# A change to a kernel

A Trainium2 kernel in raw Bass for eight cores. Each change is traced through the code before it is run; then its result is given, and at the end why.

## The inputs

From the reference program:

~~~python
kernel_name = 'mk_sandwich_d2_jaxref_1024_06e271'
~~~

The reference program's inputs, by name, type and shape, before any split over the cores:

~~~text
L0_attn_x: float32 [8, 2048, 1024]
L0_attn_W_qkv: float32 [1024, 3072]
L0_attn_b_qkv: float32 [3072]
L0_attn_W_vconv: float32 [1024, 3]
L0_ffn_W1: float32 [4096, 1024]
L0_ffn_b1: float32 [4096]
L0_ffn_W2: float32 [1024, 4096]
L0_ffn_b2: float32 [1024]
L1_attn_basis: float32 [1024, 256]
L1_attn_q_coeffs: float32 [256, 256]
L1_attn_k_coeffs: float32 [256, 256]
L1_attn_v_coeffs: float32 [256, 256]
L1_attn_o_coeffs: float32 [256, 256]
L1_attn_decay_logit: float32 []
L1_attn_out_scale: float32 []
L1_ffn_ln1_w: float32 [1024]
L1_ffn_ln1_b: float32 [1024]
L1_ffn_ln2_w: float32 [1024]
L1_ffn_ln2_b: float32 [1024]
L1_ffn_smha_sim: float32 [1024, 8]
L1_ffn_smha_gates: float32 [8]
L1_ffn_q_proj: float32 [8, 1024, 128]
L1_ffn_k_proj: float32 [8, 1024, 128]
L1_ffn_v_proj: float32 [8, 1024, 128]
L1_ffn_o_proj: float32 [8, 128, 1024]
L1_ffn_moe_sim: float32 [1024, 8]
L1_ffn_moe_gates: float32 [8]
L1_ffn_w1: float32 [8, 1024, 1024]
L1_ffn_w2: float32 [8, 1024, 1024]
~~~

## The kernel

This version passes the check below. Parts that the changes do not touch are left out, as marked.

~~~python
import numpy as np
from contextlib import ExitStack
import concourse.bass as bass
import concourse.mybir as mybir
from concourse.bass_utils import run_bass_kernel_spmd
F32 = mybir.dt.float32
BF16 = mybir.dt.bfloat16
AF = mybir.ActivationFunctionType
ALU = mybir.AluOpType
AX = mybir.AxisListType
T = 2048
D = 1024
NT = T // 128
ND = D // 128
EPS = 1e-5
# ... lines 16 to 20 left out
WS = REG5 + 32768
# ... lines 22 to 57 left out
    def link(self, ins):
        self.n += 1
        ins.then_inc(self.sem, 1)
        self.eng.wait_ge(self.sem, self.n)
def build():
# ... lines 63 to 75 left out
    def ps(scope, name, shape, dtype):
        return scope.enter_context(nc.psum_tensor(name, shape, dtype))
    idbf = sb("idbf", [128, 128], BF16)
# ... lines 79 to 90 left out
    mhalf = sb("mhalf", [128, 16], F32)
    bst = sb("bst", [128, 4 * 12], F32)
    mvY, mvA, mvO, mvX, mvH, mvF = [sb("mv" + c, [128, 32], F32) for c in "YAOXHF"]
    rY, rA, rO, rX, r14, rH, rF = [sb("rs" + c, [128, 16], F32) for c in ("Y", "A", "O", "X", "N", "H", "F")]
    nmY, nmA, nmO, nm14, nmH, nmF = [sb("nm" + c, [128, 16], F32) for c in ("Y", "A", "O", "N", "H", "F")]
    pt4 = sb("pt4", [128, 16], F32)
# ... lines 97 to 166 left out
    tmd = [at("tmd%d" % k, [128, D], BF16, REG3 + 24576 + 2048 * k) for k in range(2)]
# ... lines 168 to 173 left out
    rfm = [at("rfm%d" % k, [128, 256], BF16, WS + 10240 + 512 * k) for k in range(4)]
# ... lines 175 to 192 left out
    with ExitStack() as z:
        ps_tr = [ps(z, "ps_tr%d" % k, [128, 1024], BF16) for k in range(2)]
        ps_qkv = [ps(z, "ps_qkv%d" % k, [128, 512], F32) for k in range(3)]
        ps_ct = [ps(z, "ps_ct%d" % k, [128, 1024], BF16) for k in range(2)]
        ps_k = ps(z, "ps_k", [128, 64], F32)
    with ExitStack() as z:
        ps_s = ps(z, "ps_s", [128, 2048], F32)
        with ExitStack() as y:
            ps_at = ps(y, "ps_at", [128, 1024], BF16)
        with ExitStack() as y:
            ps_b0 = ps(y, "ps_b0", [128, 512], F32)
            ps_o = ps(y, "ps_o", [128, 1024], F32)
            ps_n2 = ps(y, "ps_n2", [128, 1024], BF16)
    with ExitStack() as z:
        ps_h = [ps(z, "ps_h%d" % k, [128, 512], F32) for k in range(4)]
        ps_y = [ps(z, "ps_y%d" % k, [128, 512], F32) for k in range(3)]
        with ExitStack() as y:
            ps_w = ps(y, "ps_w", [128, 1024], BF16)
        with ExitStack() as y:
            ps_wf = ps(y, "ps_wf", [128, 512], F32)
# ... lines 213 to 221 stand in the diff
                ps_sbf = ps(x, "ps_sbf", [128, 512], F32)
            with ExitStack() as x:
                ps_sab = ps(x, "ps_sab", [128, 1024], BF16)
                ps_sbb = ps(x, "ps_sbb", [128, 1024], BF16)
# ... lines 226 to 230 left out
        ps_ng = ps_sbf[:, 256:392]
    with ExitStack() as z:
        ps_S = ps(z, "ps_S", [128, 2048], F32)
        ps_T = ps(z, "ps_T", [128, 1024], BF16)
        ps_om = ps(z, "ps_om", [128, 1024], F32)
        ps_ag = ps(z, "ps_ag", [128, 512], F32)
    with ExitStack() as z:
        ps_i5 = [ps(z, "ps_i5%s" % nm, [128, 1024], F32) for nm in "ab"]
        ps_m5 = [ps(z, "ps_m5%d" % k, [128, 512], F32) for k in range(4)]
# ... lines 240 to 262 left out
    s_yvar, s_yr, s_x2y = [sem(n) for n in ("y_var", "y_rstd", "x2_made")]
# ... lines 264 to 270 left out
    s_pft, s_pfe, s_dh, s_hu, s_hb, s_q1, s_q1e, s_qd = [
        sem(n) for n in ("pf_transposed", "pf_ready", "state_psum", "state_updated", "state_ready", "q_psum",
                         "q_ready", "q_decayed")]
    s_st, s_ste, s_rr, s_re, s_lo, s_m4, s_r4, s_x3, s_x3st = [
        sem(n) for n in ("st_psum", "st_ready", "r_psum", "r_ready", "l1out_psum", "l1out_stats", "l1out_rstd",
                         "x3_made", "x3_stored")]
    s_m5, s_r5, s_ap5, s_t5, s_e5, s_ng, s_nge, s_gr, s_gx, s_gy, s_rw = [
        sem(n) for n in ("x3_stats", "n1_rstd", "n1_applied", "n1_transposed", "n1_ready", "gate_psum",
# ... lines 279 to 301 left out
    def tile_view(tl, fc, half):
        return bass.AP(tl, half * 8 * D + fc * 128, [[NT * D, 128], [D, 8], [1, 128]])
    def fm_view(tl, i):
        return bass.AP(tl, i * 128, [[ND * T, 128], [T, ND], [1, 128]])
# ... lines 306 to 313 left out
    def grid4(tl, base):
        return bass.AP(tl, 32 * base, [[128, 128], [8, 4], [1, 8]])
    def tiles4(tl, base):
        return bass.AP(tl, 4 * base, [[16, 128], [1, 4], [0, 8]])
    def experts4(tl, mi):
# ... lines 319 to 324 stand in the diff
        return bass.AP(tl, 8 * base + 1, [[32, 128], [2, 4]])
    def xrow(i):
        return X2[:, i * D:(i + 1) * D]
    def wt_dst(j):
        c, r = j // 8, j % 8
        if r < 4:
            return bass.AP(w1c[c % 2], r * 128, [[4096, 128], [512, 8], [1, 128]])
        return bass.AP(w2c[c % 2], (r - 4) * 256, [[4096, 128], [128, 2], [1024, 4], [1, 128]])
    def wt_src(j):
        if j % 8 < 4:
            return ps_w[:]
        return bass.AP(ps_w, 0, [[1024, 128], [512, 2], [128, 4], [1, 128]])
    def tensor_program(t):
        t.wait_ge(s_gid, 1)
        t.wait_ge(s_vconst, 1)
        def n_transposes(i):
# ... lines 341 to 343 left out
            for c in range(ND):
                ins = t.transpose(ps_tr[i % 2][:, c * 128:(c + 1) * 128], n0t[i % 2][:, c * 128:(c + 1) * 128], idbf[:])
# ... lines 346 to 357 left out
        def conv_transposes(fc, q):
# ... lines 359 to 364 left out
            for j in range(8):
                ins = t.transpose(ps_ct[c % 2][:, j * 128:(j + 1) * 128],
                                  src[:, (q % 2) * 1024 + j * 128:(q % 2) * 1024 + (j + 1) * 128], idbf[:])
# ... lines 368 to 402 left out
        def scores(i):
# ... lines 404 to 412 left out
            t.matmul(ps_s[:, W - 128:W], idbf[:], mneg[:], start=False, stop=True).then_inc(s_sps, 1)
# ... lines 414 to 466 left out
        def l1_setup(k):
# ... lines 468 to 481 left out
            else:
                c, half = (k - 6) // 2, k % 2
# ... lines 484 to 507 left out
        def ffn_outer(n):
# ... lines 509 to 514 left out
            for u in range(4):
                for half in range(2):
                    k = 8 * n + 2 * u + half
                    if k >= 3:
                        t.wait_ge(s_yadd, k - 2)
                    for ic in range(4):
                        ins = t.matmul(ps_y[k % 3][:], hf[n % 2][:, ic * 512 + u * 128:ic * 512 + (u + 1) * 128],
                                       w2c[c % 2][:, ic * 1024 + half * 512:ic * 1024 + (half + 1) * 512],
# ... lines 523 to 531 left out
        def proj_unit(k):
            p, e = k // 8, k % 8
            if e == 0:
                t.wait_ge(s_e5, p + 1)
            if k == 0:
                t.wait_ge(s_wq[0], 240)
            if k == 5:
                t.wait_ge(s_wq[1], 144)
            if k >= 2:
                t.wait_ge(s_pja, k - 1)
            for cc in range(ND):
                ins = t.matmul(ps_pj[k % 2][:], n1b[p // 4 % 2][:, cc * 512 + (p % 4) * 128:cc * 512 + (p % 4 + 1) * 128],
                               wqkv[:, e * 3072 + cc * 384:e * 3072 + (cc + 1) * 384],
                               start=(cc == 0), stop=(cc == ND - 1))
            ins.then_inc(s_pj, 1)
            if e == 1 and p > 0:
                qk_transposes(p - 1)
        def qk_transposes(p):
# ... lines 550 to 555 left out
            elif s4 < 4 and p % 4 == 0:
                t.wait_ge(s_pfe, 4 * s4 + 4)
            elif s4 < 4 and p % 4 == 1:
                t.wait_ge(s_ste, 4 * s4 + 4)
            for x in range(2):
                ins = t.transpose(ps_qk[:, x * 128:(x + 1) * 128], qk_tm[p % 2][:, x * 128:(x + 1) * 128], idbf[:])
            ins.then_inc(s_qkt, 1)
# ... lines 563 to 570 stand in the diff
                ins = t.transpose(ps_t[p % 2][:, c * 128:(c + 1) * 128], tmc[p % 2][:, c * 128:(c + 1) * 128], idbf[:])
            ins.then_inc(s_t3, 1)
        def p_matmuls(p):
            t.wait_ge(s_e3, p + 1)
            if p == 0:
                t.wait_ge(s_yadd, 256)
            if p % 4 > 0:
                t.wait_ge(s_pe, p)
            elif p > 0:
                t.wait_ge(s_re, p)
            for c in range(ND):
                ins = t.matmul(ps_pr, n3t[p % 2][:, c * 128:(c + 1) * 128], basis_b[:, c * 256:(c + 1) * 256],
                               start=(c == 0), stop=(c == ND - 1))
            ins.then_inc(s_p, 1)
# ... lines 585 to 595 stand in the diff
                t.matmul(dst[:, 0:128], tok(cc), tok(cc), start=(cc == 0), stop=(cc == ND - 1))
            for cc in range(ND):
                ins = t.matmul(dst[:, 128:136], tok(cc), sim_b[mi][:, cc * 8:(cc + 1) * 8],
                               start=(cc == 0), stop=(cc == ND - 1))
            ins.then_inc(s_ng, 1)
        def n1_gate(p):
            t.wait_ge(s_e5, p + 1)
            if p % 4 > 0:
                t.wait_ge(s_nge, p)
            elif p > 0:
                t.wait_ge(s_qke, p - 1)
            else:
# ... lines 608 to 628 stand in the diff
                if u > 0:
                    t.wait_ge(s_pfe, p)
                elif s4 > 0:
                    t.wait_ge(s_nge, p0)
                    if s4 > 1:
                        t.wait_ge(s_qke, 4 * (s4 - 1))
                for x in range(2):
# ... lines 636 to 642 stand in the diff
                    break
                t.wait_ge(s_pd, p + 1)
                if u < 2:
                    t.wait_ge(s_e3, p0 + 4)
                else:
                    t.wait_ge(s_hu, p - 1)
# ... lines 649 to 652 left out
            for u in range(4):
# ... lines 654 to 659 left out
                for x in range(2):
                    for c in range(2):
                        ins = t.matmul(ps_q1[:, x * 128:(x + 1) * 128], Amat[:, c * 256 + x * 128:c * 256 + (x + 1) * 128],
# ... lines 663 to 669 stand in the diff
                if u > 0:
                    t.wait_ge(s_ste, p)
                elif s4 > 0:
                    t.wait_ge(s_qke, 4 * (s4 - 1) + 1)
                else:
                    t.wait_ge(s_pfe, 4)
                for c in range(2):
                    ins = t.matmul(ps_st, pf[u][:, c * 128:(c + 1) * 128], q1[u][:, c * 128:(c + 1) * 128],
# ... lines 678 to 684 stand in the diff
                t.wait_ge(s_qd, p + 1)
                t.wait_ge(s_hb, p + 1)
                if u > 0:
# ... lines 688 to 690 left out
                for x in range(2):
                    t.matmul(ps_pr[:, x * 128:(x + 1) * 128], p_tm[u][:, x * 128:(x + 1) * 128], STm[u][:],
                             start=True, stop=False)
                    for c in range(2):
                        ins = t.matmul(ps_pr[:, x * 128:(x + 1) * 128], Hb[p % 4][:, c * 256 + x * 128:c * 256 + (x + 1) * 128],
# ... lines 696 to 726 stand in the diff
        def pt_block(i, bg):
            n = cgrp[i] + bg
            j0, j1 = bg * 8, min(i + 1, bg * 8 + 8)
            if bg == 0:
# ... lines 731 to 733 left out
                elif i >= 2:
# ... lines 735 to 737 left out
            for j in range(j0, j1):
                ins = t.transpose(ps_T[:, (j - j0) * 128:(j - j0 + 1) * 128], P2[i % 2][:, j * 128:(j + 1) * 128], idbf[:])
            ins.then_inc(s_ptt, 1)
        def o_proj(i, half):
            if half == 0:
# ... lines 743 to 747 left out
            for e in range(8):
                ins = t.matmul(ps_om[:, half * 512:(half + 1) * 512], afm[i % 2][:, e * 128:(e + 1) * 128],
                               op_b[:, e * 1024 + half * 512:e * 1024 + (half + 1) * 512],
# ... lines 751 to 754 left out
        for it in range(NT + 5):
            if it < NT:
# ... lines 757 to 765 left out
                ins = t.matmul(ps_S[:, W - 128:W], idbf[:], mneg[:], start=False, stop=True)
# ... lines 767 to 787 left out
            if 0 <= i < NT:
# ... lines 789 to 792 left out
                for e in range(8):
                    ins = t.transpose(ps_T[:, e * 128:(e + 1) * 128], asc[i % 2][:, e * 128:(e + 1) * 128], idbf[:])
# ... lines 795 to 851 left out
    def vector_program(v):
        ch = Chain(v, s_dvc)
        nbs = [0]
        def half_stats(src, u):
            for half in range(2):
                ins = v.bn_stats(bst[:, 12 * u + 6 * half:12 * u + 6 * half + 6], src[:, half * 512:(half + 1) * 512])
            ins.then_inc(s_bs, 1)
            nbs[0] += 1
            v.wait_ge(s_bs, nbs[0])
# ... lines 861 to 863 left out
        for i in range(NT + 3):
            if i < NT:
# ... lines 866 to 868 left out
                v.bn_aggr(mvH[:, 2 * i:2 * i + 2], bst[:, 12 * (i % 4):12 * (i % 4) + 12]).then_inc(s_m1, 1)
# ... lines 870 to 874 left out
        for fc in range(ND):
# ... lines 876 to 883 left out
            v.scalar_tensor_tensor(cfm[:, 0:T - 1], vc[:, 1:T], wv_pp[:, fc * 3 + 2:fc * 3 + 3],
                                   cfm[:, 0:T - 1], ALU.mult, ALU.add).then_inc(s_cb, 1)
# ... lines 886 to 892 left out
            if fc == 0:
                v.wait_ge(s_kl, 160)
                v.wait_ge(s_kc, 1)
                for mi in range(2):
                    ch.link(v.tensor_mul(simsq[:], sim_b[mi][:], sim_b[mi][:]))
                    v.tensor_reduce(rn_pp[:, 8 * mi:8 * mi + 8], bass.AP(simsq, 0, [[64, 128], [1, 8], [8, 8]]),
                                    AX.X, ALU.add).then_inc(s_kd, 1)
# ... lines 900 to 917 left out
        def tau_sums():
            v.wait_ge(s_abs, 64)
            v.tensor_reduce(sm[:, 9:10], asums[:, 0:32], AX.X, ALU.add)
            v.tensor_reduce(sm[:, 10:11], asums[:, 32:64], AX.X, ALU.add).then_inc(s_tau, 1)
# ... lines 922 to 930 left out
        for it in range(NT + 2):
            i = it - 2
            if i >= 0:
                v.wait_ge(s_o, i + 1)
                v.scalar_tensor_tensor(o_sb[i % 2][:], D_tm[:, i * D:(i + 1) * D], npii[:, i:i + 1], ps_o[:],
                                       ALU.mult, ALU.add).then_inc(s_oev, 1)
                v.wait_ge(s_oev, i + 1)
                half_stats(o_sb[i % 2], i % 4)
                v.bn_aggr(mvA[:, 2 * i:2 * i + 2], bst[:, 12 * (i % 4):12 * (i % 4) + 12]).then_inc(s_mt, 1)
# ... lines 940 to 944 left out
            if i >= 0:
                v.wait_ge(s_rt, i + 1)
                v.wait_ge(s_xl[i % 4], 16 * (i // 4 + 1))
                v.scalar_tensor_tensor(xin[i % 4][:], o_sb[i % 2][:], rA[:, i:i + 1], xin[i % 4][:],
                                       ALU.mult, ALU.add).then_inc(s_x1m, 1)
                v.wait_ge(s_x1m, i + 1)
                half_stats(xin[i % 4], i % 4)
                v.bn_aggr(mvF[:, 2 * i:2 * i + 2], bst[:, 12 * (i % 4):12 * (i % 4) + 12]).then_inc(s_m2, 1)
            i = it - 1
            if 0 <= i < NT:
# ... lines 955 to 957 left out
                ch.link(v.tensor_reduce(npii[:, i:i + 1], dscr[:], AX.X, ALU.add))
            if it == NT:
                tau_sums()
        def ternary(j):
# ... lines 962 to 969 left out
            v.scalar_tensor_tensor(wtb[j % 2][:], twa, taus[:, 2 * m:2 * m + 1], thr[:],
                                   ALU.is_gt, ALU.add).then_inc(s_wt, 1)
        for j in range(8):
            ternary(j)
        def y_stats(x):
            i = y_order[x]
            if x >= 2:
                v.wait_ge(s_x2y, x - 1)
            half_stats(xrow(i), x % 2)
            v.bn_aggr(mvY[:, 2 * i:2 * i + 2], bst[:, 12 * (x % 2):12 * (x % 2) + 12]).then_inc(s_yvar, 1)
        def x2_make(x):
            i = y_order[x]
            v.wait_ge(s_yr, x + 1)
            v.wait_ge(s_xr[x % 2], 16 * (x // 2 + 1))
            v.scalar_tensor_tensor(xrow(i), xrow(i), rY[:, i:i + 1], xr[x % 2][:],
                                   ALU.mult, ALU.add).then_inc(s_x2y, 1)
        def n3_stats(p):
            half_stats(xrow(15 - p), p % 4)
            v.bn_aggr(mvA[:, 2 * p:2 * p + 2], bst[:, 12 * (p % 4):12 * (p % 4) + 12]).then_inc(s_m3, 1)
        def n3_evict(p):
            v.wait_ge(s_t3, p + 1)
            if p >= 2:
                v.wait_ge(s_p, p - 1)
            v.tensor_copy(n3t[p % 2][:], ps_t[p % 2][:]).then_inc(s_e3, 1)
        v.wait_ge(s_rows, 32)
        for n in range(32):
# ... lines 996 to 999 left out
            if n == 31:
                x2_make(11)
                v.wait_ge(s_x2y, 4)
            for u in range(4):
                i = g_ * 4 + u
                for half in range(2):
                    k = 8 * n + 2 * u + half
                    dd = X2[:, i * D + half * 512:i * D + (half + 1) * 512]
                    v.wait_ge(s_y, k + 1)
                    if c == 0:
                        v.tensor_add(dd, ps_y[k % 3][:], b2_bc[:, half * 512:(half + 1) * 512]).then_inc(s_yadd, 1)
                    else:
                        v.wait_ge(s_yadd, 8 * (4 * c - 4 + g_) + 2 * u + half + 1)
                        v.tensor_add(dd, dd, ps_y[k % 3][:]).then_inc(s_yadd, 1)
                x = 4 * (n - 28) + u
                if 28 <= n < 31:
                    v.wait_ge(s_yadd, 8 * n + 2 * u + 2)
                    y_stats(x)
                    if x > 0:
                        x2_make(x - 1)
                elif n == 31:
                    n3_stats(u)
        v.wait_ge(s_yadd, 256)
        y_stats(12)
        y_stats(13)
# ... lines 1025 to 1035 stand in the diff
            a, w = acc[p % 2], rw1_tm[:, p * 8 + e:p * 8 + e + 1]
            if e == 0:
                v.wait_ge(s_rw, p // 4 + 1)
            v.wait_ge(s_pj, k + 1)
            if k > 0:
                v.wait_ge(s_pja, k)
            if e == 0:
                v.tensor_scalar(a[:], ps_pj[k % 2][:], w, None, ALU.mult).then_inc(s_pja, 1)
            elif e < 7:
                v.scalar_tensor_tensor(a[:], ps_pj[k % 2][:], w, a[:], ALU.mult, ALU.add).then_inc(s_pja, 1)
            else:
                if p >= 2:
                    v.wait_ge(s_qkt, p - 1)
                v.scalar_tensor_tensor(qk_tm[p % 2][:], ps_pj[k % 2][:, 0:256], w, a[:, 0:256], ALU.mult, ALU.add)
                v.scalar_tensor_tensor(v_tm[:, i * 128:(i + 1) * 128], ps_pj[k % 2][:, 256:384], w, a[:, 256:384],
                                       ALU.mult, ALU.add).then_inc(s_pja, 1)
            if e == 1 and p > 0:
                qk_evict(p - 1)
# ... lines 1054 to 1058 left out
        def gate_evict(n, src, col):
            v.wait_ge(s_ng, n + 1)
            ch.link(v.tensor_mul(dscr[:], src[:, 0:128], idf32[:]))
            v.tensor_copy(lgall[:, col * 8:(col + 1) * 8], src[:, 128:136])
            v.tensor_reduce(glst[:, col:col + 1], dscr[:], AX.X, ALU.add).then_inc(s_nge, 1)
            v.wait_ge(s_nge, n + 1)
        def gating(mi, base, rw):
            n = 4 * mi + base
            sl = slice(32 * base, 32 * base + 32)
# ... lines 1068 to 1074 left out
            v.tensor_scalar(act16[:, 4 * base:4 * base + 4], bass.AP(t8a, 32 * base, [[128, 128], [8, 4]]),
# ... lines 1076 to 1083 left out
            ch.link(v.tensor_mul(t8a[:, sl], t8a[:, sl], mka[:, sl]))
            ch.link(v.tensor_reduce(act16[:, 4 * base:4 * base + 4], grid4(t8a, base), AX.X, ALU.add))
            ch.link(v.reciprocal(act16[:, 4 * base:4 * base + 4], act16[:, 4 * base:4 * base + 4]))
# ... lines 1087 to 1111 stand in the diff
                if p >= 4:
# ... lines 1113 to 1119 stand in the diff
                    break
                v.wait_ge(s_dh, p + 1)
                v.wait_ge(s_hb, p + 1)
                v.scalar_tensor_tensor(Hf[:], Hf[:], kpow[:, 257:258], ps_dh[u % 2][:], ALU.mult,
# ... lines 1124 to 1130 stand in the diff
                if p >= 4:
# ... lines 1132 to 1163 stand in the diff
            if it < NT:
                v.wait_ge(s_sp, it + 1)
                v.reduce_max(smx[:, it:it + 1], ps_S[:, 0:128 * (it + 1)], AX.X, negate=True).then_inc(s_mx, 1)
# ... lines 1167 to 1179 left out
            if 0 <= i < NT:
                v.wait_ge(s_om, 2 * i + 2)
                v.scalar_tensor_tensor(xrow(i), xrow(i), rX[:, 15 - i:16 - i], ps_om[:], ALU.mult,
                                       ALU.add).then_inc(s_hs, 1)
                v.wait_ge(s_hs, i + 1)
                half_stats(xrow(i), i % 4)
                v.bn_aggr(mvH[:, 2 * i:2 * i + 2], bst[:, 12 * (i % 4):12 * (i % 4) + 12]).then_inc(s_m7, 1)
            i = it - 1
            if 0 <= i < NT:
# ... lines 1189 to 1191 left out
                v.tensor_tensor(asc[i % 2][:].rearrange("p (e h) -> p e h", e=8),
                                bass.AP(ps_ag, 0, [[512, 128], [0, 8], [1, 128]]),
                                bass.AP(rwr, (i % 2) * 8, [[16, 128], [1, 8], [0, 128]]),
                                ALU.mult).then_inc(s_asc, 1)
            i = it - 5
            if 0 <= i < NT:
                gate_evict(16 + i, ps_ag[:, 128:264], i)
                if i % 4 == 3:
                    gating(1, i // 4, rw2_tm)
        def out_make(i):
            v.wait_ge(s_rF, i + 1)
            v.wait_ge(s_xbF, i + 1)
            v.scalar_tensor_tensor(xrow(i), xrow(i), rF[:, i:i + 1], x3r[i % 4][:], ALU.mult,
                                   ALU.add).then_inc(s_oF, 1)
        for n in range(32):
            e, g_ = n // 4, n % 4
            for u in range(4):
                i = g_ * 4 + u
                for half in range(2):
                    k = 8 * n + 2 * u + half
                    dd = X2[:, i * D + half * 512:i * D + (half + 1) * 512]
# ... lines 1213 to 1215 left out
                    v.scalar_tensor_tensor(dd, ps_m5[k % 4][:], rw2_tm[:, i * 8 + e:i * 8 + e + 1], dd,
                                           ALU.mult, ALU.add).then_inc(s_mev, 1)
                if e == 7:
                    v.wait_ge(s_mev, 8 * n + 2 * u + 2)
                    half_stats(xrow(i), i % 4)
                    v.bn_aggr(mvF[:, 2 * i:2 * i + 2], bst[:, 12 * (i % 4):12 * (i % 4) + 12]).then_inc(s_mF, 1)
# ... lines 1222 to 1224 left out
    def scalar_program(s):
        ch = Chain(s, s_acc)
# ... lines 1227 to 1278 left out
        def p_evict1(i, bg):
# ... lines 1280 to 1284 left out
            s.activation(PT1[:, j0 * 128:j1 * 128], ps_at[:, 0:(j1 - j0) * 128], AF.Identity).then_inc(s_atev, 1)
        def n2a_apply(i):
# ... lines 1287 to 1289 left out
            s.activation(n2t[i % 2][:], xin[i % 4][:], AF.Identity, bias=nmF[:, i:i + 1],
                         scale=rF[:, i:i + 1]).then_inc(s_ap2, 1)
        def n2a_evict(i):
            s.wait_ge(s_t2, i + 1)
            s.activation(fm_view(act_fm, i), ps_n2[:].rearrange("p (c t) -> p c t", c=ND), AF.Identity).then_inc(s_e2, 1)
# ... lines 1295 to 1316 left out
        def wt_evict(j):
            s.wait_ge(s_wtr, j + 1)
            s.activation(wt_dst(j), wt_src(j), AF.Identity).then_inc(s_wev, 1)
# ... lines 1320 to 1325 left out
        def l1_setup_evict(k):
            s.wait_ge(s_su, k + 1)
            if k < 2:
                ins = s.activation(basisT[:, k * 1024:(k + 1) * 1024], ps_w[:], AF.Identity)
            elif k < 6:
                ins = s.activation((Amat if k < 4 else BTm)[:, (k % 2) * 256:(k % 2 + 1) * 256], ps_wf[:, 0:256], AF.Identity)
            else:
                ins = s.activation(Zb[:, (k - 6) * 512:(k - 5) * 512], ps_wf[:], AF.Identity, scale=osc_pp[:, 0:1])
# ... lines 1334 to 1346 left out
        def n3_apply(p):
            s.wait_ge(s_r3, p // 4 + 1)
            if p >= 2:
                s.wait_ge(s_t3, p - 1)
            s.activation(tmc[p % 2][:], xrow(15 - p), AF.Identity, bias=nmA[:, p:p + 1],
                         scale=rA[:, p:p + 1]).then_inc(s_ap3, 1)
        def p_evict(p):
            s.wait_ge(s_p, p + 1)
            if p >= 4:
# ... lines 1356 to 1362 stand in the diff
                         scale=r14[:, p:p + 1]).then_inc(s_ap5, 1)
        def n1_evict(p):
            s.wait_ge(s_t5, p + 1)
            if p >= 8 and p % 4 == 0:
# ... lines 1367 to 1388 stand in the diff
                if p >= 4:
                    s.wait_ge(s_st, p - 3)
                    s.wait_ge(s_qd, p - 3)
                s.activation(q1[u][:], ps_q1, AF.Identity).then_inc(s_q1e, 1)
            for u in range(4):
# ... lines 1394 to 1397 left out
                s.activation(rfm[u][:], ps_pr, AF.Identity).then_inc(s_re, 1)
            n1_apply(p0)
            n1_apply(p0 + 1)
            n1_evict(p0)
            n1_apply(p0 + 2)
# ... lines 1403 to 1409 stand in the diff
                s.wait_ge(s_mx, it + 1)
                if it >= 2:
                    s.wait_ge(s_ptt, cgrp[it - 1])
# ... lines 1413 to 1415 left out
            if 0 <= i < NT:
# ... lines 1417 to 1419 left out
                s.activation(afm[i % 2][:], ps_T[:], AF.Identity).then_inc(s_ate, 1)
            i = it - 3
            if 0 <= i < NT:
# ... lines 1423 to 1425 left out
                s.activation(tmh[i % 2][:], xrow(i), AF.Identity, bias=nmH[:, i:i + 1],
                             scale=rH[:, i:i + 1]).then_inc(s_ap7, 1)
            i = it - 4
            if 0 <= i < NT:
                s.wait_ge(s_t7, i + 1)
                for c in range(ND):
                    ins = s.activation(act_fm[:, c * T + i * 128:c * T + (i + 1) * 128],
                                       ps_T[:, c * 128:(c + 1) * 128], AF.Identity,
# ... lines 1434 to 1438 left out
        def x3_shift(i):
            s.wait_ge(s_x3r[i % 4], 16 * (i // 4 + 1))
            s.wait_ge(s_rF, i + 1)
            s.activation(x3r[i % 4][:], x3r[i % 4][:], AF.Identity, bias=nmF[:, i:i + 1]).then_inc(s_xbF, 1)
# ... lines 1443 to 1454 left out
    def gpsimd_program(g):
        ch = Chain(g, s_poc)
        ch.link(g.iota(idbf[:], [[1, 128]], base=0, channel_multiplier=-1, allow_small_or_imprecise_dtypes=True))
        g.tensor_single_scalar(idbf[:], idbf[:], 0.0, ALU.is_equal).then_inc(s_gid, 1)
        ch.link(g.memset(mhalf[:], -0.5))
# ... lines 1460 to 1469 left out
        for i in range(NT):
            g.wait_ge(s_m1, i + 1)
            ch.link(g.tensor_scalar(pt4[:, 0:1], mvH[:, 2 * i + 1:2 * i + 2], EPS, 1.0, ALU.add, ALU.mult))
            ch.link(g.tensor_tensor(rH[:, i:i + 1], pt4[:, 0:1], mhalf[:, 0:1], ALU.pow))
            g.tensor_scalar(nmH[:, i:i + 1], mvH[:, 2 * i:2 * i + 1], rH[:, i:i + 1], -1.0,
                            ALU.mult, ALU.mult).then_inc(s_r1, 1)
            if i == 1:
                g.wait_ge(s_bql, 16)
                g.tensor_scalar(bqs[:], bq_pp[:, 0:8], 1.0 / 32.0, 0.0, ALU.mult, ALU.add).then_inc(s_bq, 1)
# ... lines 1479 to 1512 left out
        for i in range(NT):
            g.wait_ge(s_mt, i + 1)
            ch.link(g.tensor_scalar(pt4[:, 0:1], rsum[:, i:i + 1], rsum[:, i:i + 1], EPS, ALU.mult, ALU.mult))
            ch.link(g.tensor_tensor(pt4[:, 0:1], pt4[:, 0:1], mvA[:, 2 * i + 1:2 * i + 2], ALU.add))
            g.tensor_tensor(rA[:, i:i + 1], pt4[:, 0:1], mhalf[:, 0:1], ALU.pow).then_inc(s_rt, 1)
# ... lines 1518 to 1520 left out
            ch.link(g.tensor_scalar(pt4[:, 1:2], mvF[:, 2 * i + 1:2 * i + 2], EPS, 1.0, ALU.add, ALU.mult))
            ch.link(g.tensor_tensor(rF[:, i:i + 1], pt4[:, 1:2], mhalf[:, 0:1], ALU.pow))
# ... lines 1523 to 1538 left out
        def moa_weights(e):
            for x, nm in enumerate(("q_proj", "k_proj", "v_proj")):
                g.dma_start(out=bass.AP(wqkv, e * 3072 + x * 128, [[24576, 128], [384, 8], [1, 128]]),
                            in_=inp["L1_ffn_" + nm][e * 1024:(e + 1) * 1024, :].rearrange("(c p) h -> p c h", p=128)
                            ).then_inc(s_wq[e // 5], 16)
        def y_rstd(x):
            i = y_order[x]
            g.wait_ge(s_yvar, x + 1)
            ch.link(g.tensor_scalar(pt4[:, 0:1], mvY[:, 2 * i + 1:2 * i + 2], EPS, 1.0, ALU.add, ALU.mult))
            g.tensor_tensor(rY[:, i:i + 1], pt4[:, 0:1], mhalf[:, 0:1], ALU.pow).then_inc(s_yr, 1)
# ... lines 1549 to 1551 left out
        v4, w4 = pt4[:, 0:4], pt4[:, 4:8]
        def n3_rstd(s4):
            g4 = slice(4 * s4, 4 * s4 + 4)
            g.wait_ge(s_m3, 4 * s4 + 4)
            ch.link(g.tensor_scalar(v4, var4(mvA, s4), EPS, 1.0, ALU.add, ALU.mult))
# ... lines 1557 to 1562 stand in the diff
            moa_weights(e)
        for x in range(12):
            y_rstd(x)
        n3_rstd(0)
        for x in range(12, 16):
            y_rstd(x)
# ... lines 1569 to 1576 stand in the diff
                g.wait_ge(s_kd, 7)
                if p >= 4:
                    g.wait_ge(s_dh, p - 3)
                g.tensor_scalar(pd[u][:], p_tm[u][:], kpow[:, 256:257], 0.0, ALU.mult, ALU.add).then_inc(s_pd, 1)
            for u in range(4):
# ... lines 1582 to 1587 left out
                else:
                    g.wait_ge(s_hu, p)
                    g.tensor_copy(Hb[p % 4], Hf[:]).then_inc(s_hb, 1)
            for u in range(4):
# ... lines 1592 to 1595 left out
                g.tensor_tensor(qd[u][:].rearrange("p (c t) -> p c t", c=2), q1[u][:].rearrange("p (c t) -> p c t", c=2),
                                bass.AP(kpow, 128, [[258, 128], [0, 2], [1, 128]]), ALU.mult).then_inc(s_qd, 1)
            if s4 == 0:
                g.wait_ge(s_y, 256)
# ... lines 1600 to 1622 stand in the diff
        g.wait_ge(s_pj, 128)
        g.dma_start(out=op_b[:].rearrange("p (e c) -> p e c", e=8),
# ... lines 1625 to 1627 left out
        def gate_rnorm(base):
            g.wait_ge(s_nge, 16 + 4 * base + 4)
            ch.link(g.tensor_scalar(v4, glst[:, 4 * base:4 * base + 4], 1e-24, 1.0, ALU.max, ALU.mult))
            g.tensor_tensor(den16[:, 4 * base:4 * base + 4], v4, mhalf[:, 0:4], ALU.pow).then_inc(s_gr, 1)
# ... lines 1632 to 1642 left out
        for i in range(NT):
            g.wait_ge(s_m7, i + 1)
            ch.link(g.tensor_scalar(pt4[:, 0:1], mvH[:, 2 * i + 1:2 * i + 2], EPS, 1.0, ALU.add, ALU.mult))
            ch.link(g.tensor_tensor(rH[:, i:i + 1], pt4[:, 0:1], mhalf[:, 0:1], ALU.pow))
# ... lines 1647 to 1656 left out
        for i in range(NT):
            g.wait_ge(s_mF, i + 1)
            ch.link(g.tensor_scalar(pt4[:, 0:1], mvF[:, 2 * i + 1:2 * i + 2], EPS, 1.0, ALU.add, ALU.mult))
            ch.link(g.tensor_tensor(rF[:, i:i + 1], pt4[:, 0:1], mhalf[:, 0:1], ALU.pow))
            ch.link(g.tensor_scalar(pt4[:, 1:2], mvF[:, 2 * i:2 * i + 1], rF[:, i:i + 1], -1.0, ALU.mult, ALU.mult))
            ch.link(g.tensor_tensor(pt4[:, 1:2], pt4[:, 1:2], nmY[:, i:i + 1], ALU.add))
            ch.link(g.tensor_tensor(pt4[:, 1:2], pt4[:, 1:2], nmT[:, i:i + 1], ALU.add))
            g.tensor_tensor(nmF[:, i:i + 1], pt4[:, 1:2], nmO[:, 15 - i:16 - i], ALU.add).then_inc(s_rF, 1)
    def sync_program(q):
# ... lines 1666 to 1678 left out
        def abs_load(k):
# ... lines 1680 to 1682 left out
            elif k >= 28:
                q.wait_ge(s_abs, k - 3)
            elif k >= 2:
# ... lines 1686 to 1711 left out
        for x in range(NT):
            i = y_order[x]
            if x >= 2:
                q.wait_ge(s_x2y, x - 1)
            q.dma_start(out=xr[x % 2][:], in_=x1_sc[i * 128:(i + 1) * 128, :]).then_inc(s_xr[x % 2], 16)
        for p in range(NT):
            i = 15 - p
            q.wait_ge(s_x3, p + 1)
            q.dma_start(out=x4_sc[i * 128:(i + 1) * 128, :], in_=xrow(i)).then_inc(s_x3st, 16)
        q.wait_ge(s_x3st, 256)
        q.wait_ge(s_mi, 112)
        for i in range(NT + 4):
            if i >= 4:
                q.wait_ge(s_oF, i - 3)
                q.dma_start(out=out[(i - 4) * 128:(i - 3) * 128, :], in_=xrow(i - 4)).then_inc(s_out, 16)
# ... lines 1727 to 1750 left out
~~~

## The check

Each version is built for the chip and then run in the instruction-level simulator with its race detector on. The run must end, and the outputs must be finite and agree with the reference within bounds. A version can fail by a data race, a semaphore race, a deadlock, NaN or inf, wrong values, a read of memory that it has not written, or a refusal by the build. The simulator fills memory that was never written with NaN and refuses most reads of bytes that still belong to an earlier tile.

## Change 1, to the kernel above

~~~diff
--- before.py
+++ after.py
@@ -213,9 +213,11 @@
     with ExitStack() as z:
         with ExitStack() as y:
             ps_t = [ps(y, "ps_t%d" % k, [128, 1024], BF16) for k in range(2)]
+            ps_n1 = [ps(y, "ps_n1%d" % k, [128, 1024], BF16) for k in range(2)]
         with ExitStack() as y:
             ps_dh = [ps(y, "ps_dh%d" % k, [128, 512], F32) for k in range(2)]
-            ps_lo = ps(y, "ps_lo", [128, 1024], F32)
+        with ExitStack() as y:
+            ps_lo = [ps(y, "ps_lo%d" % k, [128, 1024], F32) for k in (1, 0)][::-1]
             ps_pj = [ps(y, "ps_pj%d" % k, [128, 384], F32) for k in range(2)]
             with ExitStack() as x:
                 ps_sa = ps(x, "ps_sa", [128, 512], F32)
@@ -319,6 +321,10 @@
         return bass.AP(tl, 8 * mi, [[16, 128], [0, 4], [1, 8]])
     def top4(tl, base, k, e):
         return bass.AP(tl, 32 * base + k, [[128, 128], [8, 4], [0, e]])
+    def mean2(tl, j):
+        return bass.AP(tl, 4 * j, [[32, 128], [2, 2]])
+    def var2(tl, j):
+        return bass.AP(tl, 4 * j + 1, [[32, 128], [2, 2]])
     def mean4(tl, base):
         return bass.AP(tl, 8 * base, [[32, 128], [2, 4]])
     def var4(tl, base):
@@ -563,8 +569,7 @@
         def n3_transposes(p):
             t.wait_ge(s_ap3, p + 1)
             if p % 4 < 2:
-                if p >= 4:
-                    t.wait_ge(s_e5, p - 1)
+                t.wait_ge(s_x3, p // 4 * 4)
             else:
                 t.wait_ge(s_e3, p - 1)
             for c in range(ND):
@@ -585,11 +590,11 @@
         def n1_transposes(p):
             t.wait_ge(s_ap5, p + 1)
             if p % 4 < 2:
-                t.wait_ge(s_hu, min(p // 4 * 4 + 4, 15))
+                t.wait_ge(s_x3, p // 4 * 4 + 3)
             else:
                 t.wait_ge(s_e5, p - 1)
             for c in range(ND):
-                ins = t.transpose(ps_t[p % 2][:, c * 128:(c + 1) * 128], tmd[p % 2][:, c * 128:(c + 1) * 128], idbf[:])
+                ins = t.transpose(ps_n1[p % 2][:, c * 128:(c + 1) * 128], tmd[p % 2][:, c * 128:(c + 1) * 128], idbf[:])
             ins.then_inc(s_t5, 1)
         def gate_matmuls(n, tok, mi, dst):
             for cc in range(ND):
@@ -608,21 +613,20 @@
                 t.wait_ge(s_ste, 4)
             gate_matmuls(p, lambda cc: n1b[p // 4 % 2][:, cc * 512 + (p % 4) * 128:cc * 512 + (p % 4 + 1) * 128],
                          0, ps_ng)
-        for s4 in range(5):
+        n3_transposes(0)
+        n3_transposes(1)
+        p_matmuls(0)
+        n3_transposes(2)
+        p_matmuls(1)
+        n3_transposes(3)
+        p_matmuls(2)
+        p_matmuls(3)
+        for s4 in range(4):
             k = 32 * (s4 - 1)
             p0 = 4 * s4
-            if s4 == 4:
-                for x in range(32):
-                    proj_unit(k + x)
-                break
-            n3_transposes(p0)
-            n3_transposes(p0 + 1)
-            for u in range(4):
-                p_matmuls(p0 + u)
-                if s4 > 0:
-                    proj_unit(k + u)
-                if u < 2:
-                    n3_transposes(p0 + u + 2)
+            if s4 > 0:
+                proj_unit(k)
+                proj_unit(k + 1)
             for u in range(4):
                 p = p0 + u
                 t.wait_ge(s_pe, p + 1)
@@ -636,7 +640,7 @@
                     ins = t.transpose(ps_pf[:, x * 128:(x + 1) * 128], p_tm[u][:, x * 128:(x + 1) * 128], idbf[:])
                 ins.then_inc(s_pft, 1)
                 if s4 > 0:
-                    proj_unit(k + 4 + u)
+                    proj_unit(k + 2 + u)
             for u in range(4):
                 p = p0 + u
                 if p == 15:
@@ -663,7 +667,7 @@
                                        pf[u][:, c * 128:(c + 1) * 128], start=(c == 0), stop=(c == 1))
                 ins.then_inc(s_q1, 1)
                 if s4 > 0:
-                    proj_unit(k + 8 + u)
+                    proj_unit(k + 6 + u)
             for u in range(4):
                 p = p0 + u
                 t.wait_ge(s_q1e, p + 1)
@@ -678,7 +682,7 @@
                                    start=(c == 0), stop=(c == 1))
                 ins.then_inc(s_st, 1)
                 if s4 > 0:
-                    proj_unit(k + 12 + u)
+                    proj_unit(k + 10 + u)
             for u in range(4):
                 p = p0 + u
                 t.wait_ge(s_ste, p + 1)
@@ -696,31 +700,59 @@
                                        qd[u][:, c * 128:(c + 1) * 128], start=False, stop=(c == 1))
                 ins.then_inc(s_rr, 1)
                 if s4 > 0:
-                    proj_unit(k + 16 + u)
+                    proj_unit(k + 14 + u)
             for u in range(4):
                 p = p0 + u
                 t.wait_ge(s_re, p + 1)
-                if p > 0:
-                    t.wait_ge(s_x3, p)
+                if u == 0:
+                    t.wait_ge(s_e5, p0)
+                elif u == 1:
+                    t.wait_ge(s_hu, min(p0 + 4, 15))
+                else:
+                    t.wait_ge(s_x3, p - 1)
                 for half in range(2):
                     for c in range(2):
-                        ins = t.matmul(ps_lo[:, half * 512:(half + 1) * 512], rfm[u][:, c * 128:(c + 1) * 128],
+                        ins = t.matmul(ps_lo[u % 2][:, half * 512:(half + 1) * 512], rfm[u][:, c * 128:(c + 1) * 128],
                                        Zb[:, c * 1024 + half * 512:c * 1024 + (half + 1) * 512],
                                        start=(c == 0), stop=(c == 1))
                 ins.then_inc(s_lo, 1)
                 if s4 > 0:
-                    proj_unit(k + 20 + 2 * u)
-                    proj_unit(k + 21 + 2 * u)
+                    proj_unit(k + 18 + 2 * u)
+                    proj_unit(k + 19 + 2 * u)
             n1_transposes(p0)
             n1_transposes(p0 + 1)
-            for u in range(4):
-                if s4 > 0:
-                    proj_unit(k + 28 + u)
-                if u >= 1:
-                    n1_gate(p0 + u - 1)
-                if u < 2:
-                    n1_transposes(p0 + u + 2)
+            if s4 > 0:
+                proj_unit(k + 26)
+            n1_gate(p0)
+            n1_transposes(p0 + 2)
+            n1_gate(p0 + 1)
+            if s4 > 0:
+                proj_unit(k + 27)
+            n1_transposes(p0 + 3)
+            if s4 < 3:
+                n3_transposes(p0 + 4)
+                n3_transposes(p0 + 5)
+            if s4 > 0:
+                proj_unit(k + 28)
+            n1_gate(p0 + 2)
+            if s4 < 3:
+                p_matmuls(p0 + 4)
+                n3_transposes(p0 + 6)
             n1_gate(p0 + 3)
+            if s4 > 0:
+                proj_unit(k + 29)
+            if s4 < 3:
+                p_matmuls(p0 + 5)
+                n3_transposes(p0 + 7)
+                p_matmuls(p0 + 6)
+            if s4 > 0:
+                proj_unit(k + 30)
+            if s4 < 3:
+                p_matmuls(p0 + 7)
+            if s4 > 0:
+                proj_unit(k + 31)
+        for x in range(32):
+            proj_unit(96 + x)
         qk_transposes(15)
         def n2_tok(i):
             return lambda cc: act_fm[:, cc * T + i * 128:cc * T + (i + 1) * 128]
@@ -1025,11 +1057,11 @@
         n3_evict(0)
         n3_evict(1)
         x2_make(12)
+        n3_evict(2)
         x2_make(13)
+        n3_evict(3)
         y_stats(14)
         y_stats(15)
-        x2_make(14)
-        x2_make(15)
         def proj_add(k):
             p, e = k // 8, k % 8
             i = 15 - p
@@ -1087,25 +1119,20 @@
             v.tensor_tensor(grid4(rw, base), grid4(t8a, base), tiles4(act16, base), ALU.mult).then_inc(s_rw, 1)
             v.wait_ge(s_rw, n + 1)
         ch.link(v.memset(Hf[:], 0.0))
-        for s4 in range(5):
+        def l1_update(p):
+            i, u = 15 - p, p % 4
+            v.wait_ge(s_r4, p + 1)
+            v.scalar_tensor_tensor(xrow(i), ps_lo[u % 2][:], rO[:, p:p + 1], xrow(i), ALU.mult,
+                                   ALU.add).then_inc(s_x3, 1)
+            v.wait_ge(s_x3, p + 1)
+            half_stats(xrow(i), u)
+            v.bn_aggr(mvX[:, 2 * p:2 * p + 2], bst[:, 12 * u:12 * u + 12]).then_inc(s_m5, 1)
+        for s4 in range(4):
             k = 32 * (s4 - 1)
             p0 = 4 * s4
-            if s4 == 4:
-                for x in range(32):
-                    proj_add(k + x)
-                break
-            if s4 == 1:
-                v.wait_ge(s_x2y, 16)
             if s4 > 0:
-                for u in range(4):
-                    n3_stats(p0 + u)
-                n3_evict(p0)
-                n3_evict(p0 + 1)
-            for u in range(4):
-                if s4 > 0:
-                    proj_add(k + u)
-                if u < 2:
-                    n3_evict(p0 + u + 2)
+                proj_add(k)
+                proj_add(k + 1)
             for u in range(4):
                 p = p0 + u
                 v.wait_ge(s_pft, p + 1)
@@ -1113,7 +1140,7 @@
                     v.wait_ge(s_st, p - 3)
                 v.tensor_copy(pf[u][:], ps_pf).then_inc(s_pfe, 1)
                 if s4 > 0:
-                    proj_add(k + 4 + u)
+                    proj_add(k + 2 + u)
             for u in range(4):
                 p = p0 + u
                 if p == 15:
@@ -1124,7 +1151,11 @@
                                        ALU.add).then_inc(s_hu, 1)
             if s4 > 0:
                 for u in range(4):
-                    proj_add(k + 8 + u)
+                    proj_add(k + 6 + u)
+            else:
+                x2_make(14)
+                x2_make(15)
+                v.wait_ge(s_x2y, 16)
             for u in range(4):
                 p = p0 + u
                 v.wait_ge(s_st, p + 1)
@@ -1132,32 +1163,49 @@
                     v.wait_ge(s_rr, p - 3)
                 v.tensor_tensor(STm[u][:], ps_st, kpow[:, 0:128], ALU.mult).then_inc(s_ste, 1)
                 if s4 > 0:
-                    proj_add(k + 12 + u)
+                    proj_add(k + 10 + u)
             if s4 > 0:
                 for u in range(4):
-                    proj_add(k + 16 + u)
+                    proj_add(k + 14 + u)
             for u in range(4):
                 p = p0 + u
-                i = 15 - p
                 v.wait_ge(s_lo, p + 1)
-                half_stats(ps_lo, u)
+                half_stats(ps_lo[u % 2], u)
                 v.bn_aggr(mvO[:, 2 * p:2 * p + 2], bst[:, 12 * u:12 * u + 12]).then_inc(s_m4, 1)
+                if u > 0:
+                    l1_update(p - 1)
                 if s4 > 0:
-                    proj_add(k + 20 + 2 * u)
-                    proj_add(k + 21 + 2 * u)
-                v.wait_ge(s_r4, p + 1)
-                v.scalar_tensor_tensor(xrow(i), ps_lo[:], rO[:, p:p + 1], xrow(i), ALU.mult,
-                                       ALU.add).then_inc(s_x3, 1)
-                v.wait_ge(s_x3, p + 1)
-                half_stats(xrow(i), u)
-                v.bn_aggr(mvX[:, 2 * p:2 * p + 2], bst[:, 12 * u:12 * u + 12]).then_inc(s_m5, 1)
-            for u in range(4):
-                if s4 > 0:
-                    proj_add(k + 28 + u)
-                if u >= 1:
-                    gate_evict(p0 + u - 1, ps_ng, p0 + u - 1)
+                    proj_add(k + 18 + 2 * u)
+                    proj_add(k + 19 + 2 * u)
+            l1_update(p0 + 3)
+            if s4 < 3:
+                for u in range(4):
+                    n3_stats(p0 + 4 + u)
+            if s4 > 0:
+                proj_add(k + 26)
+            gate_evict(p0, ps_ng, p0)
+            gate_evict(p0 + 1, ps_ng, p0 + 1)
+            if s4 > 0:
+                proj_add(k + 27)
+            if s4 < 3:
+                n3_evict(p0 + 4)
+                n3_evict(p0 + 5)
+            if s4 > 0:
+                proj_add(k + 28)
+            gate_evict(p0 + 2, ps_ng, p0 + 2)
+            if s4 < 3:
+                n3_evict(p0 + 6)
             gate_evict(p0 + 3, ps_ng, p0 + 3)
+            if s4 > 0:
+                proj_add(k + 29)
+            if s4 < 3:
+                n3_evict(p0 + 7)
             gating(0, s4, rw1_tm)
+            if s4 > 0:
+                proj_add(k + 30)
+                proj_add(k + 31)
+        for x in range(32):
+            proj_add(96 + x)
         qk_evict(15)
         v.wait_ge(s_x3st, 256)
         for it in range(NT + 6):
@@ -1356,7 +1404,7 @@
                 s.wait_ge(s_rr, p - 3)
             s.activation(p_tm[p % 4][:], ps_pr, AF.Identity).then_inc(s_pe, 1)
         def n1_apply(p):
-            s.wait_ge(s_r5, p // 4 + 1)
+            s.wait_ge(s_r5, p // 2 + 1)
             if p >= 2:
                 s.wait_ge(s_t5, p - 1)
             s.activation(tmd[p % 2][:], xrow(15 - p), AF.Identity, bias=nm14[:, p:p + 1],
@@ -1367,22 +1415,22 @@
                 s.wait_ge(s_pj, 8 * (p - 4))
             for c in range(ND):
                 ins = s.activation(n1b[p // 4 % 2][:, c * 512 + (p % 4) * 128:c * 512 + (p % 4 + 1) * 128],
-                                   ps_t[p % 2][:, c * 128:(c + 1) * 128], AF.Identity,
+                                   ps_n1[p % 2][:, c * 128:(c + 1) * 128], AF.Identity,
                                    bias=lnw_pp[:, 8 + c:9 + c], scale=lnw_pp[:, c:c + 1])
             ins.then_inc(s_e5, 1)
         def gate_exp(mi, base):
             s.wait_ge(s_gx, 4 * mi + base + 1)
             s.activation(t8a[:, 32 * base:32 * base + 32], lgall[:, 32 * base:32 * base + 32],
                          AF.Exp).then_inc(s_gy, 1)
+        n3_apply(0)
+        n3_apply(1)
+        n3_apply(2)
+        p_evict(0)
+        n3_apply(3)
+        for p in range(1, 4):
+            p_evict(p)
         for s4 in range(4):
             p0 = 4 * s4
-            n3_apply(p0)
-            n3_apply(p0 + 1)
-            n3_apply(p0 + 2)
-            p_evict(p0)
-            n3_apply(p0 + 3)
-            for u in range(1, 4):
-                p_evict(p0 + u)
             for u in range(4):
                 p = p0 + u
                 s.wait_ge(s_q1, p + 1)
@@ -1403,7 +1451,17 @@
             n1_evict(p0 + 1)
             n1_apply(p0 + 3)
             n1_evict(p0 + 2)
+            if s4 < 3:
+                n3_apply(p0 + 4)
             n1_evict(p0 + 3)
+            if s4 < 3:
+                n3_apply(p0 + 5)
+                p_evict(p0 + 4)
+                n3_apply(p0 + 6)
+                p_evict(p0 + 5)
+                n3_apply(p0 + 7)
+                p_evict(p0 + 6)
+                p_evict(p0 + 7)
             gate_exp(0, s4)
         for it in range(NT + 6):
             if it < NT:
@@ -1557,6 +1615,26 @@
             ch.link(g.tensor_tensor(rA[:, g4], v4, mhalf[:, 0:4], ALU.pow))
             ch.link(g.tensor_tensor(w4, mean4(mvA, s4), rA[:, g4], ALU.mult))
             g.tensor_scalar(nmA[:, g4], w4, -1.0, 0.0, ALU.mult, ALU.add).then_inc(s_r3, 1)
+        def l1_rstd(p):
+            g.wait_ge(s_m4, p + 1)
+            ch.link(g.tensor_scalar(pt4[:, 0:1], mvO[:, 2 * p + 1:2 * p + 2], EPS, 1.0, ALU.add, ALU.mult))
+            g.tensor_tensor(rO[:, p:p + 1], pt4[:, 0:1], mhalf[:, 0:1], ALU.pow).then_inc(s_r4, 1)
+            g.wait_ge(s_r4, p + 1)
+            ch.link(g.tensor_scalar(nmO[:, p:p + 1], mvO[:, 2 * p:2 * p + 1], rO[:, p:p + 1], -1.0,
+                                    ALU.mult, ALU.mult))
+        def n1_rstd(j):
+            g2 = slice(2 * j, 2 * j + 2)
+            v2, w2 = pt4[:, 0:2], pt4[:, 4:6]
+            g.wait_ge(s_m5, 2 * j + 2)
+            ch.link(g.tensor_scalar(v2, var2(mvX, j), EPS, 1.0, ALU.add, ALU.mult))
+            ch.link(g.tensor_tensor(rX[:, g2], v2, mhalf[:, 0:2], ALU.pow))
+            ch.link(g.tensor_tensor(v2, rX[:, g2], rX[:, g2], ALU.mult))
+            ch.link(g.tensor_tensor(v2, v2, var2(mvX, j), ALU.mult))
+            ch.link(g.tensor_scalar(v2, v2, EPS, 1.0, ALU.add, ALU.mult))
+            ch.link(g.tensor_tensor(v2, v2, mhalf[:, 0:2], ALU.pow))
+            ch.link(g.tensor_tensor(r14[:, g2], v2, rX[:, g2], ALU.mult))
+            ch.link(g.tensor_tensor(w2, mean2(mvX, j), r14[:, g2], ALU.mult))
+            g.tensor_scalar(nm14[:, g2], w2, -1.0, 0.0, ALU.mult, ALU.add).then_inc(s_r5, 1)
         g.wait_ge(s_y, 224)
         g.wait_ge(s_wtr, 64)
         for e in range(5):
@@ -1569,8 +1647,6 @@
         for s4 in range(4):
             p0 = 4 * s4
             g4 = slice(p0, p0 + 4)
-            if s4 > 0:
-                n3_rstd(s4)
             for u in range(4):
                 p = p0 + u
                 g.wait_ge(s_pe, p + 1)
@@ -1600,23 +1676,11 @@
                 for e in range(5, 8):
                     moa_weights(e)
             for u in range(4):
-                p = p0 + u
-                g.wait_ge(s_m4, p + 1)
-                ch.link(g.tensor_scalar(pt4[:, 0:1], mvO[:, 2 * p + 1:2 * p + 2], EPS, 1.0, ALU.add, ALU.mult))
-                g.tensor_tensor(rO[:, p:p + 1], pt4[:, 0:1], mhalf[:, 0:1], ALU.pow).then_inc(s_r4, 1)
-                g.wait_ge(s_r4, p + 1)
-                ch.link(g.tensor_scalar(nmO[:, p:p + 1], mvO[:, 2 * p:2 * p + 1], rO[:, p:p + 1], -1.0,
-                                        ALU.mult, ALU.mult))
-            g.wait_ge(s_m5, p0 + 4)
-            ch.link(g.tensor_scalar(v4, var4(mvX, s4), EPS, 1.0, ALU.add, ALU.mult))
-            ch.link(g.tensor_tensor(rX[:, g4], v4, mhalf[:, 0:4], ALU.pow))
-            ch.link(g.tensor_tensor(v4, rX[:, g4], rX[:, g4], ALU.mult))
-            ch.link(g.tensor_tensor(v4, v4, var4(mvX, s4), ALU.mult))
-            ch.link(g.tensor_scalar(v4, v4, EPS, 1.0, ALU.add, ALU.mult))
-            ch.link(g.tensor_tensor(v4, v4, mhalf[:, 0:4], ALU.pow))
-            ch.link(g.tensor_tensor(r14[:, g4], v4, rX[:, g4], ALU.mult))
-            ch.link(g.tensor_tensor(w4, mean4(mvX, s4), r14[:, g4], ALU.mult))
-            g.tensor_scalar(nm14[:, g4], w4, -1.0, 0.0, ALU.mult, ALU.add).then_inc(s_r5, 1)
+                l1_rstd(p0 + u)
+                if u >= 2:
+                    n1_rstd(2 * s4 + u - 2)
+            if s4 < 3:
+                n3_rstd(s4 + 1)
             g.wait_ge(s_nge, p0 + 4)
             ch.link(g.tensor_scalar(v4, glst[:, g4], 1e-24, 1.0, ALU.max, ALU.mult))
             g.tensor_tensor(den16[:, g4], v4, mhalf[:, 0:4], ALU.pow).then_inc(s_gr, 1)
~~~

### Trace

1. Diff in order.
 - PSUM: new `ps_n1` (2 banks); `ps_dh` alone in its scope; `ps_lo` becomes two tiles in a new scope with `ps_pj`.
 - `mean2`/`var2` views added.
 - `n3_transposes` and `n1_transposes` wait on `s_x3`; n1 writes `ps_n1`.
 - Tensor: group 0's n3/p work hoisted, later groups' moved into the n1 tail; projection units renumbered; `lo` alternates tiles with new waits.
 - Vector: `x2_make(14/15)` moved, `l1_update` lagged by one, n3 stats and evictions moved.
 - Scalar: n3/p work moved; `s_r5` counted per pair.
 - GpSimd: `l1_rstd`, `n1_rstd(j)`, `n3_rstd(s4 + 1)`.

2. PSUM map, counting from the base of scope z. `ps_t` takes banks 0, 1 and `ps_n1` banks 2, 3. After release `ps_dh` takes 0, 1. After that release, `for k in (1, 0)` allocates `ps_lo1` on 0–1 and `ps_lo0` on 2–3; `[::-1]` makes `ps_lo[0]` banks 2–3 and `ps_lo[1]` banks 0–1. `ps_pj` still starts at 4 + 4 = 8 KiB, as with 4 + 4 before, so the total is unchanged.

3. Does a write meet a live reader in banks 0–1? The order is n3 transposes, dh, lo u=1, lo u=3, next n3.
 - dh u<2 waits `s_e3, p0 + 4`, so every `ps_t` eviction is done; u>=2 waits `s_hu, p - 1`, the update of p-2.
 - lo u=1 waits `s_hu, min(p0 + 4, 15)`: 4 for group 0, 15 for group 3, where p=15 has no dh.
 - lo u=3 waits `s_x3, p0 + 2`, so the update of p0+1, last reader of `ps_lo[1]`, is done.
 - Next n3 at p=4 waits `s_x3, 4`, so the update of p=3 is done; p=6 waits `s_e3, 5`.
 The Trainium skill says the chip does not arbitrate two engines in one bank and quadrant; each handover here has a completion wait.

4. Banks 2–3: lo u=0, lo u=2, n1 transposes, next lo u=0.
 - lo u=2 waits `s_x3, p0 + 1`, after `l1_update(p0)`.
 - n1 at p0 and p0+1 waits `s_x3, p0 + 3`, after `l1_update(p0 + 2)`; vector may still read p0+3, but in banks 0–1.
 - n1 at p0+2 waits `s_e5, p0 + 1`.
 - Next lo u=0 waits `s_e5, p0`, all earlier n1 evictions.
 On exit to `ps_S`: `n1_gate(15)` waits `s_e5, 16`, and `n1_transposes(14)` needs `s_ap5, 15`, hence `s_r5` 8, `s_m5` 16 and `s_x3` 16. Both halves are drained.

5. Does the lagged update deadlock? Group 1, p0=4. Vector u=0: stats of p=4, `s_m4` 5, units 18, 19. u=1: waits `s_lo` 6, then `l1_update(4)` waits `s_r4` 5 and gives `s_x3` 5. Tensor lo p=6 waits `s_x3, 5`, already given. u=2: `l1_update(5)` gives 6, which p=7 needs. GpSimd runs l1_rstd 4, 5, 6, then `n1_rstd(2)` waiting `s_m5` 6 (from `l1_update(5)`), then l1_rstd(7), so `l1_update(7)` finds `s_r4` 8. No cycle.

6. The tail, p0=4, s4=1. `proj_unit(k)` needs `proj_add(k-2)`.
 - Vector: `l1_update(7)`, n3_stats 8–11, unit 26, gates 4, 5, unit 27, n3_evict 8, 9, unit 28, gate 6, n3_evict 10, gate 7, unit 29, n3_evict 11, gating, 30, 31.
 - Tensor: n1 4, 5, unit 26, gate 4, n1 6, gate 5, unit 27, n1 7, n3 8, 9, unit 28, gate 6, p 8, n3 10, gate 7, unit 29, p 9, n3 11, p 10, unit 30, p 11, unit 31.
 - Scalar: after n1_evict(6): n3_apply 8, n1_evict 7, n3_apply 9, p_evict 8, n3_apply 10, p_evict 9, n3_apply 11, p_evict 10, 11, gate_exp.
 n3_apply(8) needs `s_r3` 3, from `n3_rstd(2)` after `s_m3` 12, which vector gives before unit 26. n3 10 needs apply 10, behind p_evict(8), behind p 8, issued earlier. n3 11 needs apply 11, behind p_evict(9), behind p 9, issued earlier. gate_exp needs p 11, which needs n3_evict(11) and unit 30; unit 30 needs only proj_add 28. Gating comes after both, so it cannot block them.

7. Shared small bank (`ps_pf`, `ps_st`, `ps_qk`, `ps_ng`, judged from the waits). Transposes of qk fall at local units 1, 9, 17, 25. Unit 9 is now in the q1 phase at u=3, behind `s_pfe, 4*s4+4`; unit 17 in the r phase at u=3, behind `s_ste, 4*s4+4`; unit 25 before `n1_gate(p0)`, which waits `s_qke, p0-1`. Vector evicts at proj_add 9, 17, 25, all before the dependent st, gate and pf steps. Unit 1 stays after the previous gates and before pf. The other qk waits are left out; the relative order around them is preserved.

8. `p_matmuls(8)` waits `s_re, 8`, and later ones wait `s_pe`, so `ps_pr` hands over safely. p_evict(8) overwrites `p_tm[0]` after `s_rr, 5`; that r matmul follows pf, and dh(4), which waited for pd(4). Readers closed.

9. `x2_make(14)` and `(15)` now follow group 0's dh loop. Do the rows exist when `n3_stats` reads them? `v.wait_ge(s_x2y, 16)` precedes it. y_stats(15) waits `s_x2y` 14, given by x2_make(13), which still comes first. n3_evict(2) and (3) now sit around x2_make(13); they need p_matmuls 0 and 1, which need only rows 15 and 14 normalised and `s_yadd` 256. Whether `xr` shares bytes with a buffer written meanwhile is in left-out lines, as are the addresses of `tmc` and `n3t`, now live beside `tmd`.

10. GpSimd operands. `var2(mvX, j)` starts at 4j+1 with step 2, count 2: j=7 gives columns 29 and 31, variances of p=14 and 15. `n1_apply` waits `p // 2 + 1`: 1, 1, 2, 2, up to 8. Within `n1_rstd`, `pt4[:, 0:2]` is reused only after linked consumers; the one unlinked read of `w2` precedes several linked steps on the same engine and partitions. The operands are in SBUF only, none in PSUM, which GpSimd cannot access.

11. `bst` slots: `l1_update(p-1)` writes slot u-1 after waiting `s_r4`, which follows that slot's `bn_aggr`. `n3_stats` reuses slots 0–3 after the mvX aggregates; each is followed by completed `bn_stats` of the in-order VectorE queue, which the skill calls strict FIFO. `n1b`: n1_evict(8) waits `s_pj, 32`, and unit 31 was issued in group 1's tail, so it is reachable.

12. No fault emerges. The riskiest new access is lo u=1 and u=3 in the banks of `ps_dh` and `ps_t`; `t.wait_ge(s_hu, min(p0 + 4, 15))` and the `s_x3` wait in `n3_transposes` close it. What remains is SBUF aliasing in the left-out lines. The forecast is a pass.

Verdict before the run: it passes the check (chance of passing: 82 in 100).

### Result

The version passed the check. It also gave the right result on a Trainium2 chip.

## Why change 1 passed

A near version deadlocked:

~~~text
DeadlockException: Deadlock detected!
simulate(): machine quiescent with 5 timeline(s) still parked — deadlock:
  Core 0: DVE waits for PE, PE waits for PL, PL waits for DVE.
  Core 0: DVE is stuck at I-16012 (EventSemaphore, just before kernel.py:1148): state_psum (Sem189) is 0 and must be >= 1. PE I-5763 (Matmult, kernel.py:654) would add 1, but comes 3 instructions after I-5760, where PE is stuck; 14 more instructions would add to it.
[cut]
~~~

From that version to this one:

~~~diff
--- before.py
+++ after.py
@@ -1061,4 +1061,6 @@
         x2_make(13)
         n3_evict(3)
+        y_stats(14)
+        y_stats(15)
         def proj_add(k):
             p, e = k // 8, k % 8
@@ -1151,4 +1153,8 @@
                 for u in range(4):
                     proj_add(k + 6 + u)
+            else:
+                x2_make(14)
+                x2_make(15)
+                v.wait_ge(s_x2y, 16)
             for u in range(4):
                 p = p0 + u
@@ -1162,10 +1168,4 @@
                 for u in range(4):
                     proj_add(k + 14 + u)
-            else:
-                y_stats(14)
-                x2_make(14)
-                y_stats(15)
-                x2_make(15)
-                v.wait_ge(s_x2y, 16)
             for u in range(4):
                 p = p0 + u
~~~

The start of group 0 could most easily have broken. GpSimd runs `y_rstd(x)` for x = 12 to 15 in program order before its first `pd` scaling. `y_rstd(14)` waits for `s_yvar` 15, which only `y_stats(14)` gives. The tensor queue needs `t.wait_ge(s_pd, p + 1)` before the first dh matmul, and vector waits on that matmul in `v.wait_ge(s_dh, p + 1)`. So both `y_stats` calls must precede vector's dh loop. They do: `y_stats(14)` and `y_stats(15)` directly follow `n3_evict(3)`. Their own waits, `s_x2y` 13 and 14, are met by the earlier `x2_make(12)` and `x2_make(13)`.

Only the two `x2_make` calls moved behind the dh loop, and no printed wait on the path to the first dh matmul needs their counts.

The near version had both `y_stats` calls after the `STm` loop. Its message names the ring: DVE waits for PE on `state_psum` (0, needs 1), PE for PL, PL for DVE. The semaphores of the last two links are not printed; likely they are `s_pd` and `s_yvar`. The rule, that each queue stops at its first unmet wait, is read from the code and matched by the message.

The trace in hindsight. Step 9 came nearest: "y_stats(15) waits `s_x2y` 14, given by x2_make(13), which still comes first" is right. It did not follow `s_yvar` through `y_rstd` to `s_pd`, the ring that the near version closed. Steps 2 to 8 hold on recount for banks and semaphore counts.

One false detail, harmless: step 9's "need only rows 15 and 14 normalised". `p_matmuls(1)` is queued behind `n3_transposes(2)`, which waits for `s_ap3` 3, so row 13 is needed too; and `n3_apply(0)` needs `s_r3`, hence `s_m3` 4.

Steps 7, 9 and 12 left doubts on left-out lines: the other qk waits, `xr`, `tmc` and `n3t`. The pass found no race there in the simulator, and the chip result was right.

To carry over. When work on one queue is deferred past a wait, list every semaphore that the deferred calls raise and check whether another in-order queue must receive it before it can satisfy that wait.
